# A change to a kernel

A Trainium2 kernel in raw Bass. Each change is traced through the code before it is run; then its result is given, and at the end why.

## The inputs

The reference program's inputs, by name, type and shape:

~~~text
x: int32 [8, 512]
L0_tok_W: float32 [8000, 192]
L0_attn_time_decay: float32 [192]
L0_attn_time_first: float32 [192]
L0_attn_time_mix_k: float32 [1, 1, 192]
L0_attn_time_mix_v: float32 [1, 1, 192]
L0_attn_time_mix_r: float32 [1, 1, 192]
L0_attn_Wk: float32 [192, 192]
L0_attn_Wv: float32 [192, 192]
L0_attn_Wr: float32 [192, 192]
L0_attn_Wo: float32 [192, 192]
L0_ffn_w_router: float32 [4, 192]
L0_ffn_gamma1: float32 [192]
L0_ffn_beta1: float32 [192]
L0_ffn_w1: float32 [1344, 192]
L0_ffn_b1: float32 [1344]
L0_ffn_w2: float32 [384, 960]
L0_ffn_b2: float32 [384]
L1_attn_ln1_w: float32 [192]
L1_attn_ln1_b: float32 [192]
L1_attn_ln2_w: float32 [192]
L1_attn_ln2_b: float32 [192]
L1_attn_in_proj_w: float32 [902, 192]
L1_attn_conv_w: float32 [512, 4]
L1_attn_conv_b: float32 [512]
L1_attn_dt_bias: float32 [6]
L1_attn_A_log: float32 [6]
L1_attn_D_skip: float32 [6]
L1_attn_ssm_norm_w: float32 [384]
L1_attn_out_proj_w: float32 [192, 384]
L1_attn_fc1_w: float32 [768, 192]
L1_attn_fc2_w: float32 [192, 384]
L1_ffn_Wr: float32 [192, 8]
L1_ffn_w1: float32 [8, 192, 768]
L1_ffn_w3: float32 [8, 192, 768]
L1_ffn_w2: float32 [8, 768, 192]
L1_ffn_s1: float32 [192, 768]
L1_ffn_s3: float32 [192, 768]
L1_ffn_s2: float32 [768, 192]
~~~

## The kernel

This version passes the check below. Parts that the changes do not touch are left out, as marked.

~~~python
from contextlib import ExitStack, contextmanager
import concourse.bass as bass
from concourse import mybir
ALU = mybir.AluOpType
ACT = mybir.ActivationFunctionType
F32 = mybir.dt.float32
BF16 = mybir.dt.bfloat16
I32 = mybir.dt.int32
AX_X = mybir.AxisListType.X
P = 128
C = 192
CH = C // 2
# ... lines 13 to 15 left out
J = T // P
# ... lines 17 to 47 left out
    def sb(name, shape, dt=F32):
        return ctx.enter_context(nc.sbuf_tensor(name, shape, dt))
# ... lines 50 to 54 left out
def bc(ap, n):
    return ap.unsqueeze(len(ap.shape)).broadcast_to([*ap.shape, n])
def setup_constants(kit):
    nc = kit.nc
    sb = tile_maker(nc, kit.ctx)
    kit.h = sb("h", [P, NB, C])
    kit.ident = sb("ident", [P, P])
    kit.ident16 = sb("ident16", [P, P], BF16)
    kit.minus_half = sb("minus_half", [P, 8])
    kit.passed = kit.pool_dma_sem("passed")
    made = kit.sem("const_made")
    with nc.Block() as block:
        @block.gpsimd
        def _(pool):
            pool.memset(kit.ident[:, :], 0.0).then_inc(made, 1)
            pool.memset(kit.ident16[:, :], 0.0).then_inc(made, 1)
            pool.memset(kit.minus_half[:, :], -0.5).then_inc(made, 1)
            pool.wait_ge(made, 3)
            for m in (kit.ident, kit.ident16):
                pool.affine_select(out=m[:, :], in_=m[:, :], compare_op=ALU.not_equal, fill=1.0, base=0,
                                   pattern=[[-1, P]], channel_multiplier=1).then_inc(made, 1)
            pool.wait_ge(made, 5)
# ... lines 77 to 124 left out
def embed_and_route(kit, a, x1, bands, dealt, moe, work, spare):
    nc = kit.nc
    R = B * EXPERTS0
    with kit.phase() as ctx:
        sb, ps = tile_maker(nc, ctx), psum_maker(nc, ctx)
# ... lines 130 to 169 left out
        count = sb("count", [P, 1])
# ... lines 171 to 180 left out
        ones, same, before = (away[:, 0, i * P:(i + 1) * P] for i in range(3))
# ... lines 182 to 201 left out
        def _(sp):
# ... lines 203 to 214 left out
            for dst, src in ((moe.gamma[:, :], a["gamma1"].broadcast_to([P, C])),
                             (moe.beta[:, :], a["beta1"].broadcast_to([P, C])),
                             (moe.b2[:, :, :], a["b2"].broadcast_to([P, 2, C])),
# ... lines 218 to 222 left out
        def _(pool):
# ... lines 224 to 259 left out
            pool.affine_select(out=before, in_=same, compare_op=ALU.is_gt, fill=0.0, base=0,
                               pattern=[[1, P]], channel_multiplier=-1).then_inc(before_ready, 1)
            y = moe.y[:, :, 0:C]
            pool.tensor_tensor(y, y, moe.gamma[:, :].unsqueeze(1).broadcast_to([P, J, C]), ALU.mult).then_inc(y_scaled, 1)
            pool.tensor_tensor(moe.w2_mlp[:, :, :], moe.w2_mlp[:, :, :], moe.w2_other[:, :, :], ALU.add)
            pool.wait_ge(y_scaled, 1)
            pool.tensor_tensor(y, y, moe.beta[:, :].unsqueeze(1).broadcast_to([P, J, C]), ALU.add)
# ... lines 267 to 269 left out
        def _(dve):
# ... lines 271 to 293 left out
            def exponents(p):
                dve.drain()
                dve.wait_ge(w_read, place[("k", p, 2)] + 1)
                for i in range(3):
                    dve.tensor_tensor_scan(omax[:, i, 1:T + 1], decay[:, i:i + 1].broadcast_to([P, T]), kT[:, i, :],
# ... lines 299 to 355 left out
            dve.tensor_scalar(tok_tmp[:, :], tok_f[:, :], 0.0, None, ALU.is_ge)
# ... lines 357 to 402 left out
            dve.tensor_copy(repeat.rearrange("p (j r) -> p j r", j=J),
                            kit.ident[0:R, 0:R].unsqueeze(1).broadcast_to([R, J, R])).then_inc(repeat_set, 1)
# ... lines 405 to 426 left out
            def count_three(q):
                for n in range(3):
                    last = dve.tensor_scalar(mark3[:, n, :], score, cand[:, n:n + 1].bitcast(F32), 0.0, ALU.is_ge, ALU.add,
                                             accum_out=count3[:, n:n + 1])
                last.then_inc(counted, 1)
                if q + 1 < QUARTS:
                    dve.tensor_tensor(next3[:, :], three[:, q + 1, :], bits[:, :].broadcast_to([P, 3]), ALU.bitwise_or)
            def two_bits(q):
                dve.wait_ge(total_ready, q + 1)
                dve.tensor_scalar(reach[:, :], ps_k[:, 4:7], float(CAP0), 0.0, ALU.is_ge, ALU.add, accum_out=above[:, :])
# ... lines 437 to 439 left out
                if q + 1 < QUARTS:
                    dve.tensor_tensor(cand[:, :], next3[:, :], add[:, :].broadcast_to([P, 3]), ALU.bitwise_or)
# ... lines 442 to 448 left out
            dve.tensor_scalar(mark, score, kth, 0.0, ALU.is_gt, ALU.add, accum_out=count[:, :])
# ... lines 450 to 472 left out
        def _(pe):
            def bank(key):
                n = place[key]
                if n >= BANKS_A:
                    pe.wait_ge(w_read, n - BANKS_A + 1)
                return ps_w[:, n % BANKS_A, :]
# ... lines 479 to 584 left out
            pe.matmul(ps_k[:, 0:1], same, count[:, :], start=True, stop=True)
# ... lines 586 to 592 left out
            def bank(key):
                act.wait_ge(w_psum, place[key] + 1)
                return ps_w[:, place[key] % BANKS_A, :]
# ... lines 596 to 682 left out
        prev, here, ahead = t > 0, t < B, t + 1 < B
# ... lines 684 to 713 left out
    return key[0] in ("y", "mlp", "xa")
def moe_attention_ffn(kit, a, x1, bands, moe, ssm, spread):
    nc = kit.nc
    with kit.phase() as ctx:
        sb, ps = tile_maker(nc, ctx), psum_maker(nc, ctx)
# ... lines 719 to 721 left out
        parts = sb("parts", [P, G3, 3, T], BF16)
# ... lines 723 to 752 left out
        by_act = {key: sum(map(read_by_act, ended[:n + 1])) for n, key in enumerate(ended)}
        by_dve = {key: n + 1 - by_act[key] for n, key in enumerate(ended)}
        block = ctx.enter_context(nc.Block())
        def bank(key):
            return ps_w[:, place[key] % BANKS, :]
        def reads(key):
            return (w_by_act, by_act[key]) if read_by_act(key) else (w_by_dve, by_dve[key])
        @block.sync
        def _(sp):
# ... lines 762 to 764 left out
            def parts_to_scratch(t, g):
# ... lines 766 to 768 left out
                sp.dma_start(spread[g], parts[:, g, :, :]).then_inc(parts_out[g], 16)
# ... lines 770 to 807 left out
        def _(pool):
            def finish_y(t):
                blocks = slice(t * J, (t + 1) * J)
                if t > 0:
# ... lines 812 to 814 left out
                    pool.tensor_tensor(y[:, :, 0:C], y[:, :, 0:C], gamma[:, :].unsqueeze(1).broadcast_to([P, J, C]), ALU.mult)
                    pool.drain()
                    pool.tensor_tensor(y[:, :, 0:C], y[:, :, 0:C], beta[:, :].unsqueeze(1).broadcast_to([P, J, C]), ALU.add)
# ... lines 818 to 841 left out
        def _(dve):
# ... lines 843 to 851 left out
            def split_high(t, g):
                key = ("qk", t, g)
                qk, hml = bank(key), parts[:, g]
# ... lines 855 to 860 left out
            def split_low(g):
                hml = parts[:, g]
# ... lines 863 to 898 left out
            def o_copy(t, k):
# ... lines 900 to 903 left out
                dve.tensor_tensor(o[:, 2 * k:2 * k + 2, :], bank(key).rearrange("p (m n) -> p m n", m=2)[:, :, 0:C],
                                  b2[:, 0:1, :].broadcast_to([P, 2, C]), ALU.add).then_inc(w_by_dve, 1)
# ... lines 906 to 988 left out
        def _(pe):
# ... lines 990 to 1088 left out
            def between(t):
                first = iter(range(LEAD, LEAD + BETWEEN))
                def row_maxima(count):
                    for _ in range(count):
# ... lines 1093 to 1213 left out
            att_copy(B - 1, 2)
            for c in range(2):
                xa_copy(B - 1, c)
DI = 2 * C
NH, HP = 6, DI // 6
DS = 64
TAPS = 4
ZW = DI + NH
KD = DI // P
LOWEST_LOG = -1e30
def rows_of(ps_pair):
    return ps_pair[:, :, :].rearrange("p k (m n) -> p (k m) n", m=2)
XORDER = (3, 0, 1, 2)
SHARES = 5
def ssm_order():
    order = []
    for t in range(-1, B):
        last, first = t >= 0, t + 1 < B
        u = t + 1
        def end(*keys):
            if last:
                order.extend((k, t, i) for k, i in keys)
        def begin(*keys):
            if first:
                order.extend((k, u, i) for k, i in keys)
# ... lines 1239 to 1245 stand in the diff
        begin(("xt", 0), ("xt", 1))
        end(("y2", 0), ("y2", 1))
        begin(("xt", 2), ("xt", 3))
        end(("g", 0), ("a", 0))
        end(("g", 1), ("a", 1), ("g", 2), ("a", 2))
        if t + 2 < B:
            order.extend(("y", t + 2, c) for c in range(2))
        end(("o", 0), ("o", 1))
    return order
class SsmInputs:
    def __init__(self, sb):
        self.lnw = sb("lnw", [P, 4, 2])
        self.w_in = sb("w_in", [P, 2 * ZW + 8 * P])
        self.wz = self.w_in[:, 0:2 * ZW].rearrange("p (k n) -> p k n", k=2)
        self.wx = self.w_in[:, 2 * ZW:].rearrange("p (k n) -> p k n", k=2)
        self.conv_w = sb("conv_w", [P, 4, TAPS])
        self.conv_b = sb("conv_b", [P, 4])
        self.dt_bias = sb("dt_bias", [P, NH])
        self.neg_a = sb("neg_a", [P, NH])
        self.stats1 = sb("d_stats1", [P, J, 6])
        self.mv1 = sb("d_mv1", [P, J, 2])
        self.var1 = sb("d_var1", [P, 2, J])
        self.rstd1 = sb("d_rstd1", [P, 2, J])
        self.xm = sb("xm", [P, 2, J, C])
        self.y = sb("d_y", [P, J, 2 * P])
# ... lines 1271 to 1279 left out
    def norm_roots(self, kit, pool):
        return pool.tensor_tensor(self.rstd1[:, :, :].rearrange("p w j -> p (w j)"),
                                  self.var1[:, :, :].rearrange("p w j -> p (w j)"), kit.minus_half[:, 0:2 * J], ALU.pow)
    def norm_rows(self, dve, rows, xm):
        for dst, k in ((self.y, 1), (xm, 0)):
            for j in range(J):
                dve.tensor_scalar(dst[:, j, 0:C], rows[:, j, :], self.mv1[:, j, 0:1], self.rstd1[:, k, j:j + 1],
                                  ALU.subtract, ALU.mult)
        dve.drain()
        return dve.tensor_copy(self.y[:, :, C:2 * P], self.y[:, :, P:C])
    def loads(self, a):
        return ((self.lnw[:, :, :], a["ln12"]), (self.wz[:, :, :], a["wz"]), (self.wx[:, :, :], a["wx"]),
                (self.conv_w[:, :, :], a["conv_w"]), (self.conv_b[:, :], a["conv_b"]),
                (self.dt_bias[:, :], a["dt_bias"].broadcast_to([P, NH])),
                (self.neg_a[:, :], a["a_log"].broadcast_to([P, NH])))
def state_space_block(kit, a, ssm):
    nc = kit.nc
    with kit.phase() as ctx:
        sb, ps = tile_maker(nc, ctx), psum_maker(nc, ctx)
        R = J * NH
        lnw, wz, wx, conv_w, conv_b = ssm.lnw, ssm.wz, ssm.wx, ssm.conv_w, ssm.conv_b
        dt_bias, neg_a, xm, y = ssm.dt_bias, ssm.neg_a, ssm.xm, ssm.y
        d_skip = sb("d_skip", [P, KD])
        norm_w = sb("norm_w", [P, KD])
        w_out = sb("w_out", [P, KD, C])
        wf1 = sb("wf1", [P, 2, 6 * P])
# ... lines 1306 to 1312 stand in the diff
        unpick = sb("unpick", [3 * 32, R, P], BF16)
        pick_half = sb("pick_half", [3 * 32, R, HP], BF16)
        stats2 = sb("d_stats2", [P, J, 6])
        mv2 = sb("d_mv2", [P, J, 2])
        var2 = sb("d_var2", [P, J])
        rstd2 = sb("d_rstd2", [P, J])
        y2 = sb("d_y2", [P, J, 2 * P])
        yT = sb("d_yT", [P, 2, T])
        y2T = sb("d_y2T", [P, 2, T])
        silu_z = sb("silu_z", [P, 2, KD, T])
        dt = sb("dt", [P, J, NH])
        dt_pos = sb("dt_pos", [P, J, NH])
        dt_e = sb("dt_e", [P, J, NH])
        dt_u = sb("dt_u", [P, J, NH])
        dt_d = sb("dt_d", [P, J, NH])
        dt_l = sb("dt_l", [P, J, NH])
        log_a = sb("log_a", [P, 3, 32])
        totals = sb("totals", [P, 2, J, NH])
        to_end = sb("to_end", [P, J, NH])
        whole = sb("whole", [P, J, KD])
        parts = sb("d_parts", [3 * 32, P], BF16)
        second = sb("d_second", [3 * 32, P], BF16)
        rest = sb("d_rest", [3 * 32, P])
        xin = sb("xin", [P, 4, TAPS - 1 + T])
        conv = sb("conv", [P, 2, 4, T])
        c_twice = sb("c_twice", [P, T])
        spread_c = sb("spread_c", [P, J - 1, KD, P])
        cb = sb("d_cb", [P, J, P])
        seg = sb("seg", [P, R, P])
        b_tm = sb("b_tm", [P, J, DS])
        dtx = sb("dtx", [P, J, DI])
        dtx_rest = sb("dtx_rest", [P, J, DI])
        state = sb("state", [P, J - 1, KD, HP])
        skip = sb("d_skip_x", [P, KD, T])
        yy = sb("yy", [P, KD, T])
        ms = sb("ms", [P, J])
        rms = sb("rms", [P, J])
        x2 = sb("x2", [P, J, C])
        gate = sb("d_gate", [P, 2, T])
        f = sb("f", [P, KD, T])
# ... lines 1353 to 1362 stand in the diff
        per_seq = dict(y=2, dt=1, x=4, z=3, sums=1, row=6, ec=3, xt=4, bt=1, cb=1, new=3, sq=4, out=2, y2=2, g=3, a=3, o=2)
        order = ssm_order()
        place = {key: n for n, key in enumerate(order)}
        LOADS = 5
        block = ctx.enter_context(nc.Block())
        def bank(key):
            return ps_w[:, place[key] % SHARES, :]
        def count(k, t, i):
            return t * per_seq[k] + i + 1
        def by_head(x):
            return x.rearrange("p (h d) -> p h d", h=NH)
        @block.sync
        def _(sp):
            for dst, src in ((d_skip[:, :], a["d_skip"]), (norm_w[:, :], a["norm_w"]), (w_out[:, :, :], a["w_out"]),
                             (wf1[:, :, :], a["wf1"]), (wf2[:, :, :], a["wf2"])):
                sp.dma_start(dst, src).then_inc(loaded, 16)
            for t in range(B):
                sp.wait_ge(conv_done, 4 * t + 1)
                if t > 0:
                    sp.wait_ge(w_psum, place["cb", t - 1, 0] + 1)
                    sp.wait_ge(spread_ready, (J - 1) * t)
                sp.dma_start(c_twice[0:DS, :], conv[DS:P, t % 2, 3, :]).then_inc(c_moved, 16)
                sp.dma_start(c_twice[DS:P, :], conv[DS:P, t % 2, 3, :]).then_inc(c_moved, 16)
        @block.gpsimd
        def _(pool):
            def rstd_1(t):
                pool.wait_ge(v1_ready, t)
# ... lines 1390 to 1403 stand in the diff
                    pool.wait_ge(ms_ready, t + 1)
                    pool.tensor_tensor(rms[:, :], ms[:, :], kit.minus_half[:, 0:J], ALU.pow).then_inc(rms_ready, 1)
                    pool.wait_ge(v2_ready, t + 1)
# ... lines 1407 to 1412 stand in the diff
                            rstd_1(t + 2)
                        pool.wait_ge(by_dve["xt"], count("xt", u, j))
                        pool.tensor_tensor(by_head(dtx_rest[:, j]), by_head(dtx[:, j]), bc(to_end[:, j, :], HP),
                                           ALU.mult).then_inc(rest_ready, 1)
            rstd_1(1)
            make()
            for t in range(-1, B):
                turn(t)
        @block.vector
        def _(dve):
            def norm_1(t):
                dve.drain()
                ssm.norm_sums(dve, kit.h[:, t * J:(t + 1) * J, :]).then_inc(v1_ready, 1)
            def apply_1(t):
                dve.wait_ge(r1_ready, t)
                dve.wait_ge(by_act["y"], count("y", t - 1, 1))
                ssm.norm_rows(dve, kit.h[:, t * J:(t + 1) * J, :], xm[:, t % 2]).then_inc(y_ready, 1)
            def step_1(t):
                key = ("dt", t, 0)
                dve.wait_ge(w_psum, place[key] + 1)
                dve.tensor_tensor(dt[:, :, :], bank(key)[:, 0:R].rearrange("p (j h) -> p j h", j=J),
                                  dt_bias[:, :].unsqueeze(1).broadcast_to([P, J, NH]), ALU.add).then_inc(by_dve["dt"], 1)
                dve.drain()
                dve.tensor_scalar(dt_pos[:, :, :], dt[:, :, :], 0.0, None, ALU.max)
                dve.tensor_scalar(dt_d[:, :, :], dt[:, :, :], -1.0, None, ALU.mult)
# ... lines 1438 to 1449 left out
            def step_3(t):
                dve.drain()
                dve.wait_ge(l_ready, t + 1)
# ... lines 1453 to 1460 left out
                dve.tensor_tensor(dt_d[:, :, :], dt[:, :, :], neg_a[:, :].unsqueeze(1).broadcast_to([P, J, NH]), ALU.mult)
                dve.drain()
                dve.tensor_scalar(log_a[:, :, 0:R], dt_d[:, :, :].rearrange("p j h -> p (j h)").unsqueeze(1)
                                  .broadcast_to([P, 3, R]), LOWEST_LOG, None, ALU.max).then_inc(log_ready, 1)
            def split_sums(t):
                key = ("sums", t, 0)
                got = bank(key)[0:96, P:2 * P]
                dve.wait_ge(w_psum, place[key] + 1)
                dve.tensor_copy(parts[:, :], got)
                if t > 0:
                    dve.wait_ge(decays_ready, t)
                dve.tensor_copy(totals[:, :, :, :].rearrange("p w j h -> p (w j h)"), bank(key)[:, 0:2 * R])\
                    .then_inc(totals_ready, 1)
                dve.drain()
                dve.tensor_tensor(rest[:, :], got, parts[:, :], ALU.subtract).then_inc(by_dve["sums"], 1)
                dve.drain()
                dve.tensor_copy(second[64:96, :], rest[64:96, :])
                dve.tensor_copy(parts[32:64, :], rest[32:64, :])
                dve.drain()
                dve.tensor_tensor(parts[64:96, :], rest[64:96, :], second[64:96, :], ALU.subtract).then_inc(parts_ready, 1)
            def conv_tile(t, i):
                m = XORDER[i]
                dve.wait_ge(by_act["x"], count("x", t, i))
                for k in range(TAPS - 1):
                    if k > 0:
                        dve.drain()
                    last = dve.scalar_tensor_tensor(out=conv[:, t % 2, m, :], in0=xin[:, m, k:k + T],
                                                    scalar=conv_w[:, m, k:k + 1], in1=conv[:, t % 2, m, :],
# ... lines 1489 to 1498 stand in the diff
                dve.tensor_tensor(spread_c[:, j], spread_c[:, j], c_twice[:, (j + 1) * P:(j + 2) * P].unsqueeze(1)
                                  .broadcast_to([P, KD, P]), ALU.mult).then_inc(spread_ready, 1)
            def times_dt(t, j):
                key = ("xt", t, j)
                dve.wait_ge(w_psum, place[key] + 1)
                dve.tensor_tensor(by_head(dtx[:, j]), by_head(bank(key)[:, 0:DI]), bc(dt[:, j, :], HP), ALU.mult)\
                    .then_inc(by_dve["xt"], 1)
            def carry(t, j):
                key = ("new", t, j)
                dve.wait_ge(w_psum, place[key] + 1)
                got = bank(key)[:, 0:KD * HP].rearrange("p (m d) -> p m d", m=KD)
                if j == 0:
                    dve.tensor_copy(state[:, 0], got).then_inc(by_dve["new"], 1)
                else:
                    dve.wait_ge(decays_ready, t + 1)
                    dve.tensor_tensor(state[:, j], state[:, j - 1], bc(whole[:, j, :], HP), ALU.mult)
                    dve.drain()
                    dve.tensor_tensor(state[:, j], state[:, j], got, ALU.add).then_inc(by_dve["new"], 1)
                dve.drain()
                dve.sem_inc(state_ready, 1)
            def gated(t, m):
                if m == 0:
                    dve.wait_ge(y_psum, J * t + J)
                dve.wait_ge(by_act["z"], count("z", t, m))
                dve.scalar_tensor_tensor(out=skip[:, m, :], in0=conv[:, t % 2, m, :], scalar=d_skip[:, m:m + 1],
# ... lines 1524 to 1526 left out
            def mean_square(t):
                dve.wait_ge(by_act["sq"], count("sq", t, J - 1))
# ... lines 1529 to 1550 left out
                dve.tensor_tensor(here, here, x2[:, :, :], ALU.add)
            def times_gate(t, m):
                key = ("a", t, m)
                dve.wait_ge(w_psum, place[key] + 1)
                dve.wait_ge(by_act["g"], count("g", t, m))
                dve.tensor_tensor(f[:, m, :], bank(key), gate[:, m % 2, :], ALU.mult).then_inc(by_dve["a"], 1)
            def add_o(t, k):
                key = ("o", t, k)
                dve.wait_ge(w_psum, place[key] + 1)
                two = slice(t * J + 2 * k, t * J + 2 * k + 2)
                dve.tensor_tensor(kit.h[:, two, :], kit.h[:, two, :],
                                  bank(key).rearrange("p (r n) -> p r n", r=2)[:, :, 0:C], ALU.add)\
                    .then_inc(by_dve["o"], 1)
            def turn(t):
                ends, begins, later = t >= 0, t + 1 < B, t + 2 < B
                u = t + 1
                if ends:
                    for j in range(J - 1):
                        carry(t, j)
                if begins:
                    step_1(u)
                    conv_tile(u, 0)
                    step_2(u)
                    conv_tile(u, 1)
                    step_3(u)
                if ends:
# ... lines 1577 to 1584 stand in the diff
                if ends:
                    add_out(t, 0)
                    add_out(t, 1)
                    norm_2(t)
                if ends:
                    apply_2(t)
                if begins:
                    for j in range(J):
                        times_dt(u, j)
                    times_cb(u, 0)
                if ends and later:
                    norm_1(t + 2)
                if ends:
                    times_gate(t, 0)
                if begins:
                    times_cb(u, 1)
                if ends and later:
                    apply_1(t + 2)
                if ends:
                    times_gate(t, 1)
                    times_gate(t, 2)
                if begins:
                    times_cb(u, 2)
                    times_cb(u, 3)
                    for j in range(J - 1):
# ... lines 1610 to 1617 left out
            heads = kit.ident16[0:96, :]
# ... lines 1619 to 1634 left out
        def _(pe):
            def free(key):
                n = place[key]
                if n >= SHARES:
                    k, t, i = order[n - SHARES]
                    for read in (by_act, by_dve):
                        if k in read:
                            pe.wait_ge(read[k], count(k, t, i))
# ... lines 1643 to 1647 left out
                if c == 0 and k == "y" and t > 0:
                    pe.wait_ge(y_ready, t)
                free(key)
                for j in range(J):
                    last = pe.transpose(bank(key)[:, j * P:(j + 1) * P], src[:, j, c * P:(c + 1) * P], kit.ident[:, :])
                last.then_inc(w_psum, 1)
            row_half = (slice(0, P // 2), slice(P // 2, P))
            def weights(key):
                k, t, i = key
                if k in ("g", "a"):
                    return wf1, (KD + i if k == "g" else i) * P, y2T
                return (wx, XORDER[i] * P, yT) if k == "x" else (wz, i * P, yT)
            def projections(*keys):
                for n, key in enumerate(keys):
                    half, (k, t, i) = row_half[n % 2], key
                    if k == "dt":
                        pe.wait_ge(by_act["y"], count("y", t, 1))
                    if (k, i) == ("g", 0):
                        pe.wait_ge(by_act["y2"], count("y2", t, 1))
                    free(key)
                    if k == "dt":
                        for j in range(J):
                            pe.matmul(bank(key)[:, j * NH:(j + 1) * NH], yT[half, 1, j * P:(j + 1) * P],
                                      wz[half, 1, DI:ZW], start=j == 0, stop=False, skip_group_check=True)
                    else:
# ... lines 1673 to 1678 stand in the diff
                                             wz[:, 0, DI:ZW], start=False, stop=j == J - 1, skip_group_check=True)
                    else:
                        w, col, rows = weights(key)
                        last = pe.matmul(bank(key), w[:, 0, col:col + P], rows[:, 0, :], start=False, stop=True)
                    last.then_inc(w_psum, 1)
            def running_sums(t):
# ... lines 1685 to 1691 stand in the diff
                pe.matmul(bank(key)[:, R:2 * R], past[:, :], flat, start=True, stop=True)
                pe.matmul(bank(key)[0:96, P:2 * P], log_a[:, :, :].rearrange("p w r -> p (w r)"), upto[:, :],
                          start=True, stop=True).then_inc(w_psum, 1)
            def spread(t, n):
                key = ("row", t, n)
                if n == 0:
                    pe.wait_ge(parts_ready, t + 1)
                if t == 0:
# ... lines 1700 to 1707 stand in the diff
                last.then_inc(w_psum, 1)
            def spread_plain(t, n):
                key = ("ec", t, n)
                if t == 0:
                    pe.wait_ge(tables, 2)
                free(key)
                flat = pick_half[:, :, :].rearrange("p r d -> p (r d)")
                for m in range(KD):
                    r = NH * (n + 1) + 2 * m
                    last = pe.matmul(bank(key)[:, m * P:(m + 1) * P], flat[:, r * HP:(r + 2) * HP], parts[:, :],
                                     start=True, stop=True)
                last.then_inc(w_psum, 1)
            def turn_x(t, j):
                key = ("xt", t, j)
                if j == 0:
                    pe.wait_ge(conv_done, 4 * t + 4)
                free(key)
                for m in range(KD):
                    last = pe.transpose(bank(key)[:, m * P:(m + 1) * P], conv[:, t % 2, m, j * P:(j + 1) * P],
                                        kit.ident[:, :])
                last.then_inc(w_psum, 1)
            def turn_b(t):
                key = ("bt", t, 0)
                free(key)
                for j in range(J):
# ... lines 1733 to 1735 left out
            def b_times_c(t):
                key = ("cb", t, 0)
# ... lines 1738 to 1743 left out
            def new_state(t, j):
                key = ("new", t, j)
                if j == 0:
                    pe.wait_ge(by_act["bt"], count("bt", t, 0))
                pe.wait_ge(rest_ready, J * t + j + 1)
# ... lines 1749 to 1755 left out
            def within_chunk(t, j):
                pe.wait_ge(mt_ready, J * t + j + 1)
                pe.wait_ge(by_dve["xt"], count("xt", t, j))
                if j == 0 and t > 0:
                    pe.wait_ge(yy_ready, KD * t)
                for m in range(KD):
                    for i in range(2):
                        h = 2 * m + i
                        last = pe.matmul(ps_y[i * HP:(i + 1) * HP, m, j * P:(j + 1) * P], dtx[:, j, h * HP:(h + 1) * HP],
                                         seg[:, NH * j + h, :], start=j == 0, stop=j == 0, tile_position=(0, i * HP),
# ... lines 1766 to 1768 left out
            def from_state(t, j):
                pe.wait_ge(state_ready, (J - 1) * t + j)
                pe.wait_ge(spread_ready, (J - 1) * t + j)
# ... lines 1772 to 1786 left out
            def output(k, t, half):
                key = (k, t, half)
                src, w = (yy, w_out) if k == "out" else (f, wf2)
                if k == "o":
                    pe.wait_ge(by_dve["a"], count("a", t, KD - 1))
                free(key)
                for r in range(2):
                    j = 2 * half + r
                    for m in range(KD):
                        last = pe.matmul(bank(key)[:, r * 256:r * 256 + C], src[:, m, j * P:(j + 1) * P], w[:, m, :],
                                         start=m == 0, stop=m == KD - 1)
                last.then_inc(w_psum, 1)
            def turn(t):
                ends, begins = t >= 0, t + 1 < B
                u = t + 1
                if ends:
                    for j in range(J - 1):
                        new_state(t, j)
                if t < 0:
                    turn_rows("y", 0, 0)
                    turn_rows("y", 0, 1)
                if begins:
                    projections(("dt", u, 0), ("x", u, 0), ("x", u, 1), ("z", u, 0))
                if ends:
                    for j in range(J):
                        within_chunk(t, j)
                    for j in range(1, J):
# ... lines 1814 to 1820 stand in the diff
                    output("out", t, 0)
                    output("out", t, 1)
                if begins:
                    for n in range(6):
                        spread(u, n)
                    b_times_c(u)
                    turn_b(u)
                    for n in range(J - 1):
                        spread_plain(u, n)
                if begins:
                    turn_x(u, 0)
                    turn_x(u, 1)
                if ends:
                    for c in range(2):
                        turn_rows("y2", t, c)
                if begins:
                    turn_x(u, 2)
                    turn_x(u, 3)
                if ends:
                    projections(("g", t, 0), ("a", t, 0))
                    projections(("g", t, 1), ("a", t, 1), ("g", t, 2), ("a", t, 2))
                if t + 2 < B:
                    for c in range(2):
                        turn_rows("y", t + 2, c)
                if ends:
                    output("o", t, 0)
# ... lines 1847 to 1853 left out
        def _(act):
            def affine(k, t, c):
# ... lines 1856 to 1858 left out
                act.activation(dst[:, c, :], bank(key), ACT.Identity, bias=lnw[:, w + 1, c:c + 1],
                               scale=lnw[:, w, c:c + 1]).then_inc(by_act[k], 1)
            def x_copy(t, i):
                key, m = ("x", t, i), XORDER[i]
                act.wait_ge(w_psum, place[key] + 1)
                if t > 0:
                    act.wait_ge(conv_ready, 4 * (t - 1) + i + 1)
# ... lines 1866 to 1868 left out
                act.activation(conv[:, t % 2, m, :], bank(key), ACT.Identity, bias=conv_b[:, m:m + 1],
                               scale=conv_w[:, m, TAPS - 1:TAPS]).then_inc(by_act["x"], 1)
            def z_silu(t, m):
# ... lines 1872 to 1875 left out
                act.activation(silu_z[:, t % 2, m, :], bank(key), ACT.Silu).then_inc(by_act["z"], 1)
            def conv_silu(t, i):
                act.wait_ge(conv_ready, 4 * t + i + 1)
                here = conv[:, t % 2, XORDER[i], :]
                act.activation(here, here, ACT.Silu).then_inc(conv_done, 1)
            def squares(t, j):
# ... lines 1882 to 1886 left out
                act.activation(got, got, ACT.Square, accum_out=ms[:, j:j + 1]).then_inc(by_act["sq"], 1)
            def decay(t):
                act.wait_ge(totals_ready, t + 1)
                if t > 0:
                    act.wait_ge(rest_ready, J * t)
                    act.wait_ge(state_ready, (J - 1) * t)
# ... lines 1893 to 1896 left out
            def spread_exp(k, t, n):
# ... lines 1898 to 1901 left out
                if k == "row":
                    act.activation(seg[:, 4 * n:4 * n + 4, :].rearrange("p r n -> p (r n)"), bank(key), ACT.Exp)\
                        .then_inc(by_act[k], 1)
                else:
                    act.activation(spread_c[:, n].rearrange("p m n -> p (m n)"), bank(key)[:, 0:KD * P], ACT.Exp)\
                        .then_inc(by_act[k], 1)
            def cb_copy(t):
                key = ("cb", t, 0)
                act.wait_ge(w_psum, place[key] + 1)
                if t > 0:
                    act.wait_ge(mt_ready, J * t)
                act.activation(cb[:, :, :].rearrange("p j n -> p (j n)"), bank(key), ACT.Copy).then_inc(by_act["cb"], 1)
            def b_copy(t):
                key = ("bt", t, 0)
                act.wait_ge(w_psum, place[key] + 1)
                act.activation(b_tm[:, :, :].rearrange("p j n -> p (j n)"), bank(key)[:, 0:J * DS], ACT.Copy)\
                    .then_inc(by_act["bt"], 1)
            def gate_silu(t, m):
# ... lines 1920 to 1923 left out
                act.activation(gate[:, m % 2, :], bank(key), ACT.Silu).then_inc(by_act["g"], 1)
            def turn(t):
                ends, begins = t >= 0, t + 1 < B
                u = t + 1
                if begins:
# ... lines 1929 to 1933 left out
                    act.activation(dt_l[:, :, :], dt_u[:, :, :], ACT.Ln).then_inc(l_ready, 1)
# ... lines 1935 to 1966 left out
            act.activation(unpick[:, :, :], bc(sel[:, :], P), ACT.Copy, scale=-1.0).then_inc(tables, 1)
# ... lines 1968 to 1976 left out
LO = P // E8
# ... lines 1978 to 1990 left out
def experts_tower(kit, a, dealt, out, out_rows):
    nc = kit.nc
    with kit.phase() as ctx:
        sb, ps = tile_maker(nc, ctx), psum_maker(nc, ctx)
# ... lines 1995 to 2023 left out
        before = sb("before", [P, P])
# ... lines 2025 to 2036 left out
        count = sb("r_count", [P, 1])
# ... lines 2038 to 2065 left out
        made, made_f, same_psum, same_ready, before_ready, shifted, exp_ready = kit.sems(
# ... lines 2067 to 2103 left out
        def _(pool):
# ... lines 2105 to 2109 left out
            pool.memset(hotT[:, :], 0.0).then_inc(made, 1)
# ... lines 2111 to 2113 left out
            pool.wait_ge(made, 1)
            pool.affine_select(out=hotT[:, :].rearrange("e (b f) -> e b f", f=E8),
                               in_=hotT[:, :].rearrange("e (b f) -> e b f", f=E8), compare_op=ALU.not_equal,
                               fill=1.0, base=0, pattern=[[0, LO], [-1, E8]], channel_multiplier=1)
            pool.memset(ones[:, :], 1.0)
            pool.iota(first_i[:, :], pattern=[[0, 1]], base=-1, channel_multiplier=CAP).then_inc(made, 1)
# ... lines 2120 to 2125 left out
            last.then_inc(made, 1)
            root(4)
            pool.iota(tag[:, :], pattern=[[-P, NB]], base=N, channel_multiplier=-1).then_inc(made, 1)
            root(5)
            pool.wait_ge(made, 4)
            pool.tensor_copy(x1[:, :, CW + 1], tag[:, :]).then_inc(made, 1)
            root(6)
            pool.wait_ge(same_ready, 1)
            pool.affine_select(out=before[:, :], in_=same[:, :], compare_op=ALU.is_gt, fill=0.0, base=0,
                               pattern=[[1, P]], channel_multiplier=-1).then_inc(before_ready, 1)
            root(7)
            pool.wait_ge(made, 5)
# ... lines 2138 to 2176 left out
        def _(dve):
# ... lines 2178 to 2200 left out
            for s in range(1, B):
# ... lines 2202 to 2205 left out
                if s == 2:
                    dve.wait_ge(made, 2)
# ... lines 2208 to 2226 left out
            def best(k, p):
# ... lines 2228 to 2231 left out
                dve.tensor_tensor(mark8[:, :, :], mark8[:, :, :], order[:, :].unsqueeze(1).broadcast_to(V), ALU.mult)
# ... lines 2233 to 2237 left out
            dve.wait_ge(made, 3)
# ... lines 2239 to 2251 left out
            dve.tensor_tensor(weight[:, :, :], peak[:, :, :], mass[:, :].unsqueeze(1).broadcast_to([P, 2, NB]), ALU.mult)
# ... lines 2253 to 2270 left out
            def count_three(q):
                for n in range(3):
                    last = dve.tensor_scalar(mark3[:, n, :], flat, cand[:, n:n + 1].bitcast(F32), 0.0, ALU.is_ge, ALU.add,
                                             accum_out=count3[:, n:n + 1])
                last.then_inc(counted, 1)
                if q + 1 < QUARTS:
                    dve.tensor_tensor(next3[:, :], three[:, q + 1, :], bits[:, :].broadcast_to([P, 3]), ALU.bitwise_or)
            def two_bits(q):
                dve.wait_ge(total_ready, q + 1)
                dve.tensor_scalar(reach[:, :], ps_k[:, 4:7], float(CAP), 0.0, ALU.is_ge, ALU.add, accum_out=above[:, :])
# ... lines 2281 to 2283 left out
                if q + 1 < QUARTS:
                    dve.tensor_tensor(cand[:, :], next3[:, :], add[:, :].broadcast_to([P, 3]), ALU.bitwise_or)
# ... lines 2286 to 2307 left out
            dve.tensor_scalar(mark_flat, flat, kth, 0.0, ALU.is_gt, ALU.add, accum_out=count[:, :])
# ... lines 2309 to 2368 left out
        def _(pe):
# ... lines 2370 to 2423 left out
            def offsets(n):
                pe.wait_ge(more_counted, n)
                if n == 1:
                    pe.matmul(ps_k[:, 1:2], same[:, :], count[:, :], start=True, stop=True)
# ... lines 2428 to 2625 left out
        kit = Kit(nc, ctx)
# ... lines 2627 to 2710 left out
~~~

## The check

Each version is built for the chip and then run in the instruction-level simulator with its race detector on. The run must end, and the outputs must be finite and agree with the reference within bounds. A version can fail by a data race, a semaphore race, a deadlock, NaN or inf, wrong values, a read of memory that it has not written, or a refusal by the build. The simulator fills memory that was never written with NaN and refuses most reads of bytes that still belong to an earlier tile.

## Change 1, to the kernel above

~~~diff
--- before.py
+++ after.py
@@ -1239,7 +1239,7 @@
         end(("new", 0), ("new", 1), ("new", 2))
         if t < 0:
             order.extend(("y", 0, c) for c in range(2))
-        begin(("dt", 0), ("x", 0), ("x", 1), ("z", 0), ("x", 2), ("x", 3), ("z", 1), ("z", 2), ("sums", 0))
+        begin(("dt", 0), ("x", 0), ("x", 1), ("z", 0), ("x", 2), ("x", 3), ("sums", 0), ("z", 1), ("z", 2))
         end(("sq", 0), ("sq", 1), ("sq", 2), ("sq", 3), ("out", 0), ("out", 1))
         begin(("row", 0), ("row", 1), ("row", 2), ("row", 3), ("row", 4), ("row", 5), ("cb", 0), ("bt", 0),
               ("ec", 0), ("ec", 1), ("ec", 2))
@@ -1306,7 +1306,6 @@
         wf2 = sb("wf2", [P, KD, C])
         upto = sb("upto", [P, P])
         past = sb("past", [P, P])
-        after16 = sb("after16", [P, 4, P], BF16)
         ones = sb("d_ones", [P, P])
         sel = sb("sel", [3 * 32, R], BF16)
         pick = sb("pick", [3 * 32, R, P], BF16)
@@ -1353,10 +1352,10 @@
         ps_w = ps("d_ps_w", [P, SHARES, T])
         ps_y = ps("d_ps_y", [P, KD, T])
         (loaded, made, sel_ready, tables, picks, a_exp, w_scaled, w_psum, y_psum, c_moved, v1_ready, r1_ready, y_ready, abs_ready, e_ready, u_ready,
-         l_ready, log_ready, parts_ready, conv_ready, conv_done, spread_ready, mt_ready, rest_ready, state_ready,
+         l_ready, log_ready, cb_masked, parts_ready, conv_ready, conv_done, spread_ready, mt_ready, rest_ready, state_ready,
          yy_ready, totals_ready, decays_ready, ms_ready, rms_ready, v2_ready, r2_ready, y2_ready) = kit.sems(
             "d_loaded d_made d_sel_ready d_tables d_picks d_a_exp d_w_scaled d_w_psum d_y_psum d_c_moved d_v1_ready d_r1_ready d_y_ready d_abs_ready "
-            "d_e_ready d_u_ready d_l_ready d_log_ready d_parts_ready d_conv_ready d_conv_done d_spread_ready d_mt_ready "
+            "d_e_ready d_u_ready d_l_ready d_log_ready d_cb_masked d_parts_ready d_conv_ready d_conv_done d_spread_ready d_mt_ready "
             "d_rest_ready d_state_ready d_yy_ready d_totals_ready d_decays_ready d_ms_ready d_rms_ready d_v2_ready d_r2_ready d_y2_ready")
         by_act = {k: kit.sem(f"d_{k}_by_act") for k in "y x z row ec cb bt sq y2 g".split()}
         by_dve = {k: kit.sem(f"d_{k}_by_dve") for k in "dt sums xt new out a o".split()}
@@ -1390,14 +1389,11 @@
                 ssm.norm_roots(kit, pool).then_inc(r1_ready, 1)
             def make():
                 pool.memset(ones[:, :], 1.0).then_inc(made, 1)
-                pool.memset(after16[:, :, :], 0.0).then_inc(made, 1)
-                pool.wait_ge(made, 2)
+                pool.wait_ge(made, 1)
                 pool.affine_select(out=upto[:, :], in_=ones[:, :], compare_op=ALU.is_ge, fill=0.0, base=0,
                                    pattern=[[1, P]], channel_multiplier=-1).then_inc(made, 1)
                 pool.affine_select(out=past[:, :], in_=ones[:, :], compare_op=ALU.is_ge, fill=0.0, base=-1,
                                    pattern=[[-1, P]], channel_multiplier=1).then_inc(made, 1)
-                pool.affine_select(out=after16[:, :, :], in_=after16[:, :, :], compare_op=ALU.is_ge, fill=LOWEST_LOG,
-                                   base=0, pattern=[[0, 4], [1, P]], channel_multiplier=-1).then_inc(made, 1)
             def turn(t):
                 ends, begins = t >= 0, t + 1 < B
                 if ends:
@@ -1407,6 +1403,9 @@
                     pool.tensor_tensor(rstd2[:, :], var2[:, :], kit.minus_half[:, 0:J], ALU.pow).then_inc(r2_ready, 1)
                 if begins:
                     u = t + 1
+                    pool.wait_ge(by_act["cb"], count("cb", u, 0))
+                    pool.tensor_tensor(cb[:, :, :], cb[:, :, :], upto[:, :].unsqueeze(1).broadcast_to([P, J, P]), ALU.mult)\
+                        .then_inc(cb_masked, 1)
                     pool.wait_ge(decays_ready, u + 1)
                     for j in range(J):
                         if j == 2 and 0 <= t < B - 2:
@@ -1489,10 +1488,11 @@
                                                     op0=ALU.mult, op1=ALU.add)
                 last.then_inc(conv_ready, 1)
             def times_cb(t, j):
-                dve.wait_ge(by_act["cb"], count("cb", t, 0))
+                dve.wait_ge(cb_masked, t + 1)
                 dve.wait_ge(by_act["row"], count("row", t, (NH * j + NH - 1) // 4))
                 here = seg[:, NH * j:NH * j + NH, :]
-                dve.tensor_tensor(here, here, cb[:, j:j + 1, :].broadcast_to([P, NH, P]), ALU.mult).then_inc(mt_ready, 1)
+                dve.scalar_tensor_tensor(out=here, in0=here, scalar=1.0, in1=cb[:, j:j + 1, :].broadcast_to([P, NH, P]),
+                                         op0=ALU.min, op1=ALU.mult).then_inc(mt_ready, 1)
             def times_c(t, j):
                 dve.wait_ge(c_moved, 32 * (t + 1))
                 dve.wait_ge(by_act["ec"], count("ec", t, j))
@@ -1577,8 +1577,8 @@
                     for m in range(KD):
                         gated(t, m)
                 if begins:
+                    split_sums(u)
                     conv_tile(u, 2)
-                    split_sums(u)
                     conv_tile(u, 3)
                 if ends:
                     mean_square(t)
@@ -1673,6 +1673,8 @@
                         w, col, rows = weights(key)
                         pe.matmul(bank(key), w[half, 1, col:col + P], rows[half, 1, :], start=True, stop=False)
                 for key in keys:
+                    if (key[0], key[2]) == ("z", 1):
+                        running_sums(key[1])
                     if key[0] == "dt":
                         for j in range(J):
                             last = pe.matmul(bank(key)[:, j * NH:(j + 1) * NH], yT[:, 0, j * P:(j + 1) * P],
@@ -1685,7 +1687,7 @@
                 key = ("sums", t, 0)
                 pe.wait_ge(log_ready, t + 1)
                 if t == 0:
-                    pe.wait_ge(made, 5)
+                    pe.wait_ge(made, 3)
                 free(key)
                 flat = log_a[:, 0, 0:R]
                 pe.matmul(bank(key)[:, 0:R], ones[:, :], flat, start=True, stop=True)
@@ -1700,8 +1702,7 @@
                     pe.wait_ge(tables, 1)
                     pe.wait_ge(picks, 1)
                 free(key)
-                pe.matmul(bank(key), kit.ident16[:, :], after16[:, :, :], start=True, stop=False)
-                pe.matmul(bank(key), parts[:, :], unpick[:, 4 * n:4 * n + 4, :], start=False, stop=False)
+                pe.matmul(bank(key), parts[:, :], unpick[:, 4 * n:4 * n + 4, :], start=True, stop=False)
                 for i in range(4):
                     last = pe.matmul(bank(key)[:, i * P:(i + 1) * P], pick[:, 4 * n + i, :], parts[:, :],
                                      start=False, stop=i == 3)
@@ -1814,7 +1815,6 @@
                         from_state(t, j)
                 if begins:
                     projections(("x", u, 2), ("x", u, 3), ("z", u, 1), ("z", u, 2))
-                    running_sums(u)
                 if ends:
                     for j in range(J):
                         turn_gated(t, j)
~~~

### Trace

1. The hunks in order.
   - `ssm_order`: `("sums", 0)` moves ahead of `("z", 1)` and `("z", 2)`, which changes `place` and the `d_ps_w` banks.
   - The buffer `after16` goes.
   - Semaphore `cb_masked` is added to both the tuple and the string, in the same position.
   - `make`: one memset and one affine_select go, and the wait falls from 2 to 1.
   - Pool `turn`: `cb` is multiplied by `upto` in place.
   - `times_cb`: it waits on `cb_masked` and uses min with 1.0, then mult.
   - DVE: `split_sums(u)` moves before `conv_tile(u, 2)`.
   - `projections`: `running_sums` is called before the second half of z1.
   - `running_sums`: `made` threshold goes from 5 to 3.
   - `spread`: the mask matmul goes, and `unpick` takes `start=True`.
   - The old `running_sums(u)` call goes.

2. Do places and PE issue agree? Call the place of dt `n`. Then x0 is n+1, x1 n+2, z0 n+3, x2 n+4, x3 n+5, sums n+6, z1 n+7, z2 n+8. The second loop increments `w_psum` for x2 and x3, then runs `running_sums`, then z1 and z2. That is place order, so every `place[key] + 1` threshold names the right result. The condition `("z", 1)` matches neither g nor a keys, nor `("z", u, 0)` in the first batch, so it is called once per u, for u=0, a middle u and B-1 alike.

3. Which groups are open together? The first loop leaves x2, x3, z1 and z2 open with `start=True, stop=False`. With `SHARES = 5`, places n+4, n+5, n+7 and n+8 are four residues and sums at n+6 is the fifth. By the Trainium skill's PSUM page, start clears bits only in its own bank and the quadrants written. The three starts of `running_sums` therefore cannot clear a partial projection. Inside its own bank, its matmuls use columns 0:R, R:2R and P:2P and each finishes in one instruction, so later clears lose nothing.

4. What does `free` now wait for? x2 frees n-1, which is new 2 of t (or y of 0 when t=-1), and x3 frees dt. z1 frees x1, z2 frees z0, and sums frees x0. Before, z1 freed x0, z2 freed x1 and sums freed z0. So PE now waits for z_silu(u,0) in the first loop, before x2 is finished. Could ACT run x_copy(u,2) ahead of z_silu(u,0)? That would be a cycle. The ACT order is in lines left out. Printed z0 is produced in the earlier PE batch, with `within_chunk` and `from_state` between, so nothing printed puts x2 ahead of it. This stays a residual risk.

5. Does `running_sums` in the middle of projections form a cycle? It waits `log_ready` of u+1, given by `step_3(u)`. DVE reaches that after step_1, conv_tile 0, step_2 and conv_tile 1, which need dt, x0, x1 and the ACT `Exp`; `step_3` itself waits for the ACT `Ln`. All PE inputs come from the first batch. ACT issues `Ln` in the first `begins` branch of `turn`; the five lines before it are left out. No printed wait makes `step_3` depend on z1. DVE then runs `gated(t, m)`, which needs PE's y work of t (issued earlier) and z of t. `split_sums(u)` then needs sums, already reachable. No printed cycle.

6. Later users of the moved banks: for t=-1, row 2 (n+11) frees sums through `by_dve["sums"]`. For t>=0 it is sq 2. DVE runs `split_sums(u)` before `mean_square(t)`, which needs sq 3, so `by_dve["sums"]` arrives first. sq 3 and out 0 free z1 and z2 through ACT. Closed on the DVE side.

7. Moving `split_sums`: it overwrites `parts`, which older `spread` and `spread_plain` matmuls read. Its wait on `w_psum` at the new sums follows those matmuls; the TensorE page says matmuls complete in program order. `totals` still waits `decays_ready`. All drains inside the function remain. `conv_tile(u,2)` and `conv_tile(u,3)` touch m=1 and m=2, and the first follows ACT by `by_act["x"]`. No shared bytes are left unordered.

8. `made`: ones gives 1, upto and past give 2 and 3. The wait of 1 covers `ones`, and 3 is the new total, so `running_sums` sees all three. A use of `made` at 4 or 5 in omitted lines cannot be judged.

9. The `cb` chain: ACT writes `cb`, and Pool waits `by_act["cb"]` at `count("cb", u, 0)` = u+1. Pool writes and increments `cb_masked`, and DVE waits t+1. The next ACT copy waits `mt_ready` at J*t, after all DVE reads, which followed the Pool write. Is `upto` ordered before the Pool read? Cb is later than sums on PE, and sums waited `made` 3, so the Pool wait carries that order. Operands are SBUF fp32, legal for GpSimd; the broadcast is a zero step on a middle dimension.

10. Can Pool block? At u it first does rms and rstd2, whose DVE sources precede `times_cb`. It then needs ACT's cb copy, whose PE source precedes `turn_x`; nothing printed makes that copy wait on `rest_ready` of u. `rstd_1(t+2)` comes later in Pool, needing xt count 2. DVE issues `times_dt` before `times_cb`, and `apply_1` after `times_cb(u,1)`. The progress order is acyclic.

11. The mask values: `upto` keeps column minus partition >= 0, exactly what `after16` left at 0.0. A masked entry, column below partition, has a difference of falling sums, so a positive exponent. Exp may be huge or inf in `seg`. `min` with 1.0 makes it 1.0, then times 0 gives 0; no inf times 0 arises. Kept entries are at most about 1, so the clamp changes only rounding. Does the transient inf itself count? It depends on the size of the decays over 128 steps, and inputs are not printed. It never enters a matmul.

12. `spread`: the `unpick` matmul covers the whole bank, four heads of 128 columns, so `start=True` clears and writes all of it. The four slice matmuls then add. `tables` and `picks` waits still cover both operands at t=0. DVE `scalar_tensor_tensor` with immediate 1.0 reads both tensors from SBUF at partition 0, in one quadrant.

13. Weighing: no printed line yields a certain fault. The riskiest new access is the in-place Pool write of `cb`, closed by `dve.wait_ge(cb_masked, t + 1)` and ACT's `mt_ready` wait. What remains is the ACT order of z0 against x2, and a possible overflow in `seg` before the clamp. The forecast is a pass.

Verdict before the run: it passes the check (chance of passing: 66 in 100).

### Result

The version produced NaN or inf.

~~~text
NonfiniteError: dt.float32@d_ps_w_set+512:[[2560, 128], [1, 512]]_acted has 32512 nonfinite elements, 49.609375%
~~~

## Trying a fix

Step 11 found this overflow. Bank 1 (+512) holds row 0, place 11 when t is -1; 32512 is 4 * 128 * 127 / 2, its whole masked triangle. `Exp` overflows before `ALU.min`, so the clamp must precede it, on the scores.

~~~diff
--- before.py
+++ after.py
@@ -1901,5 +1901,7 @@
                     act.wait_ge(y_psum, J * t)
                 if k == "row":
-                    act.activation(seg[:, 4 * n:4 * n + 4, :].rearrange("p r n -> p (r n)"), bank(key), ACT.Exp)\
+                    act.activation(bank(key), bank(key), ACT.Relu, scale=-1.0)
+                    act.drain()
+                    act.activation(seg[:, 4 * n:4 * n + 4, :].rearrange("p r n -> p (r n)"), bank(key), ACT.Exp, scale=-1.0)\
                         .then_inc(by_act[k], 1)
                 else:
~~~

Relu of the negated score, negated again by the scale of `Exp`, is min(score, 0), so every exponential is at most 1 and kept entries stay the same. The drain orders the in-place PSUM write before its read, and PE still waits for the second instruction's increment. No cross-engine wait or buffer is added. Left over are the race detector's view of that drain, and a second fault in the `cb` chain or the left-out ACT order. Chance of passing: 82 in 100.

The patched version passed the check.

The run confirms that bounding the scores before `Exp` removes the nonfinite values and that the drain satisfies the race detector; it was not run on a chip. That the nonfinite entries are the masked ones rests on the count and on the signs in step 11. The patch cures the fault without the mask matmul, at the price of a second ACT pass and a drain per row. `ALU.min` in `times_cb` is now redundant. `Exp` on `ec` takes no such differences.

## Why change 1 failed

The deciding rule is the check's own, confirmed by the message: inf in an activation's result fails, even where a later instruction would remove it. Before the change, `after16` added `LOWEST_LOG` to each masked score in PSUM, so that `Exp` gave 0 there.

A chip would probably be unharmed (not run): inf or a large finite value becomes 1.0 under min, then 0 under the masked `cb`. The Trainium skill's ScalarE page gives exp of +Inf as +Inf; the step through VectorE's min is an inference.

The trace in hindsight. Step 11 went wrong. It saw that "Exp may be huge or inf in `seg`", asked whether the transient counts, and left it with "It never enters a matmul". The check fails nonfinite values in an activation's result, not only those that reach a matmul or an output. Step 13 then ranked this beside an unseen ACT order and forecast a pass.

The printed code pointed the other way. The floor of `log_a`, `LOWEST_LOG`, is -1e30, which keeps no exponent below about 88.7, where `Exp` leaves fp32. The sums run over up to 128 steps. The new `ALU.min` with 1.0 acts after ACT has written the values that it is meant to limit.

Step 4's remaining risk, z0 against x2, is also in the patched version, because the moved `("sums", 0)` and the call of `running_sums` in `projections` stay there; it did not fail in simulation.

To carry over. When a mask added before Exp is replaced by a clamp and a multiply after it, bound the unmasked exponent. If it can pass about 88.7 in fp32, a check that rejects inf on the way fails before the clamp runs.
